# A change to a kernel

A Trainium2 kernel in raw Bass. Each change is traced through the code before it is run; then its result is given, and at the end why.

## The inputs

From the reference program:

~~~python
kernel_name = 'mk_perceiver_d1_seqx_r8_48fa9b'
~~~

The reference program's inputs, by name, type and shape:

~~~text
x: float32 [1, 128, 256]
ctx_2048: float32 [1, 2048, 256]
mask_BxS2_bk0: bool [1, 2048]
L0_xattn_norm_w: float32 [256]
L0_xattn_wq: float32 [256, 256]
L0_xattn_wk: float32 [256, 256]
L0_xattn_wv: float32 [256, 256]
L0_xattn_wo: float32 [256, 256]
L0_xattn_wg: float32 [256, 256]
L0_attn_Wq: float32 [256, 256]
L0_attn_Wk: float32 [256, 256]
L0_attn_Wv: float32 [256, 256]
L0_attn_Wo: float32 [256, 256]
L0_attn_bo: float32 [256]
L0_attn_lq1: float32 [8]
L0_attn_lq2: float32 [8]
L0_attn_lk1: float32 [8]
L0_attn_lk2: float32 [8]
L0_ffn_gate_weight: float32 [8, 256]
L0_ffn_gate_up_proj: float32 [8, 1024, 256]
L0_ffn_down_proj: float32 [8, 256, 512]
~~~

## The kernel

This version passes the check below. Parts that the changes do not touch are left out, as marked.

~~~python
from contextlib import ExitStack
import numpy as np
import concourse.bass as bass
from concourse import mybir
F32 = mybir.dt.float32
F32R = mybir.dt.float32r
U8 = mybir.dt.uint8
ALU = mybir.AluOpType
ACT = mybir.ActivationFunctionType
AX = mybir.AxisListType
# ... lines 11 to 16 stand in the diff
PAIRS = NH // 2
ROWS = 2 * HD * 3
ONES_ROW, MASK_ROW = ROWS, ROWS + 1
KROWS = ROWS + 2
BANK = 512
KCH = S // BANK
KRING = 5
KB = S // P
HALF = 2 * BANK
# ... lines 26 to 34 left out
E, I = 8, 512
IC = I // P
# ... lines 37 to 67 left out
def perceiver_layer(nc, x, ctxT, mask2, cst, norm_w, wk, wv, wqg, wo, wqkv, wo2, bo, lams, wr, wgu, wdn, out):
    with ExitStack() as ctx:
        def sb(name, shape, dt=F32):
            return ctx.enter_context(nc.sbuf_tensor(name, shape, dt))
        def sem(name):
            return ctx.enter_context(nc.semaphore(name))
# ... lines 74 to 79 left out
        ctx_hi = at("ctx_hi", [P, KC, S], 32, F32R)
        ctx_lo = at("ctx_lo", [P, KC, S], 48, F32R)
# ... lines 82 to 85 left out
        probs = [at(f"probs{i}", [P, BANK], kib) for i, kib in enumerate((128, 130, 132, 134, 150, 158))]
# ... lines 87 to 90 left out
        gu_w = [at(f"gate_up{e}", [P, KC, 2 * I], gu_at[e]) for e in range(E)]
        gu_lo = [at(f"gate_up_lo{e}", [P, KC, 2 * I], gu_at[e], F32R) for e in range(E)]
        gu_hi = [at(f"gate_up_hi{e}", [P, KC, 2 * I], gu_at[e] + 8, F32R) for e in range(E)]
        dn_w = [at(f"down{e}", [P, IC, C], dn_at[e]) for e in range(E)]
        dn_lo = [at(f"down_lo{e}", [P, IC, C], dn_at[e], F32R) for e in range(E)]
        dn_hi = [at(f"down_hi{e}", [P, IC, C], dn_at[e] + 4, F32R) for e in range(E)]
# ... lines 97 to 102 left out
        th = at("th", [P, 2, I], 148)
        h_hi, h_lo = at("h_hi", [P, 2, I], 152, F32R), at("h_lo", [P, 2, I], 156, F32R)
        cs = sb("cs", [P, C_ALL])
        ident = cs[:, C_ID:C_ID + P]
        nw = sb("nw", [P, KC])
# ... lines 108 to 114 stand in the diff
        warm, power = sb("warm", [P, P]), sb("power", [P, 1])
        stat, mv, rstd = sb("stat", [P, 1, 6]), sb("mv", [P, 1, 2]), sb("rstd", [P, 3])
        junk, h2 = sb("junk", [P, C]), sb("h2", [P, C])
        xnT = sb("xnT", [P, KC, T])
        gate = sb("gate", [P, C])
        part_max, row_max = sb("part_max", [P, NPIECE]), sb("row_max", [P, 2, ONES_ROW + 1])
        acc_s = sb("acc_s", [P, PAIRS, T])
        den, rden = sb("den", [P, NH]), sb("rden", [P, NH])
        wo_hi, wo_lo, wo2_hi, wo2_lo = wk_hi, wk_lo, wv_hi, wv_lo
        o1 = sb("o1", [P, NH, HD])
        o1f = o1[:].rearrange("p h d -> p (h d)")
        oT_hi, oT_lo = sb("oT_hi", [P, KC, T], F32R), sb("oT_lo", [P, KC, T], F32R)
        x1b = sb("x1b", [P, C])
        x1T_hi, x1T_lo = sb("x1T_hi", [P, KC, T], F32R), sb("x1T_lo", [P, KC, T], F32R)
        qd, kd, vd = sb("qd", [P, D2, SUB]), sb("kd", [P, D2 - POOL_D, SUB]), sb("vd", [P, NH, HD])
        xsum, msq, qscale = sb("xsum", [P, 2]), sb("msq", [P, 2]), sb("qscale", [P, 1])
        half_rstd, half_var = sb("half_rstd", [P, 1]), sb("half_var", [P, 1])
        smax, ssum, srec = sb("smax", [P, SUB]), sb("ssum", [P, SUB]), sb("srec", [P, SUB])
        dif, dif1 = sb("dif", [P, NH, NH]), sb("dif1", [P, NH, NH])
# ... lines 134 to 146 stand in the diff
        ld_dn = [sem(f"loaded_down{e}") for e in range(E)]
        kst_loaded = [sem(f"kstack_loaded{p}") for p in range(PAIRS)]
        out_saved = sem("out_saved")
        vchain, achain, pchain = sem("vector_chain"), sem("scalar_chain"), sem("pool_chain")
        warm_in = sem("warm_in")
        wk_split, wv_split = sem("wk_split"), sem("wv_split")
        ctx_hi_done, ctx_lo_done = sem("ctx_hi_done"), sem("ctx_lo_done")
        kproj, k_hi_done, k_lo_done = sem("k_projected"), sem("k_hi_done"), sem("k_lo_done")
        vproj, v_kept = sem("v_projected"), sem("v_kept")
# ... lines 156 to 158 left out
        xn_ready, xT_ready, xT_kept = sem("xn_ready"), sem("xT_ready"), sem("xT_kept")
# ... lines 160 to 165 left out
        oT_ready, oT_kept, wo_done = sem("oT_ready"), sem("oT_kept"), sem("wo_done")
        k_again, sums_open = sem("keys_for_pool_projected"), sem("score_sums_opened")
        qkv_done, q2_kept, v2_kept = sem("qkv_done"), sem("q2_kept"), sem("v2_kept")
        pool_part, pool_dif, pool_pv = sem("score_part_by_pool"), sem("diff_part_by_pool"), sem("pv_part_by_pool")
# ... lines 170 to 175 stand in the diff
        shifted_ready, sexp = sem("shifted_ready"), sem("scores_exp")
        dif_ready, pv_part, pv_done = sem("diff_ready"), sem("pv_part"), sem("pv_done")
        root_kept = sem("root_kept")
        sq_done, uT_kept, ssq_done, u_turned = sem("square_done"), sem("uT_kept"), sem("sum_of_squares"), sem("u_turned")
        logit_done, lg_ready, lex_done = sem("logits_done"), sem("logits_ready"), sem("logits_exp")
        gu_done, th_done = sem("gate_up_done"), sem("tanh_done")
        h_done, h_turned, x2T_rest = sem("hidden_done"), sem("hidden_turned"), sem("x2T_rest_kept")
# ... lines 183 to 186 left out
        y_done, out_ready = sem("down_done"), sem("out_ready")
        block = ctx.enter_context(nc.Block())
        def acc_place(p):
            return (6, slice(0, T)) if p == PAIRS - 1 else (6 + p // 4, slice((p % 4) * T, (p % 4 + 1) * T))
# ... lines 191 to 196 left out
        @block.sync
        def _(sp):
            def load(dst, src, name):
                sp.dma_start(dst, src).then_inc(ld[name], 16)
# ... lines 201 to 207 stand in the diff
            load(cs[:], cst, "cst")
            load_context(3)
            load(wqg_s[:], wqg, "wqg")
            load(nw[:], norm_w, "nw")
            load(mask_u8[ONES_ROW:MASK_ROW + 1, :], mask2, "mask")
            load(wv_s[:], wv, "wv")
            load(wo_s[:], wo, "wo")
            load(wo2_s[:], wo2, "wo2")
            def load_stack(p):
                m, own = p // 4, slice(32 * (p % 4), 32 * (p % 4) + 32)
                for part, tile in enumerate((k_hi, k_hi, k_lo)):
                    sp.dma_start(stack(p)[32 * part:32 * part + 32].bitcast(F32),
# ... lines 220 to 225 left out
            load(wqkv_s[:], wqkv, "wqkv")
            for dst, src in ((bo_s, bo), (lam_s, lams), (wr_s, wr)):
                load(dst[:], src, "small")
# ... lines 229 to 232 left out
            sp.wait_ge(vproj, KB)
# ... lines 234 to 256 left out
            sp.wait_ge(out_ready, 1)
            sp.dma_start(out, x2[:]).then_inc(out_saved, 16)
            sp.wait_ge(out_saved, 16)
        @block.scalar
        def _(act):
            for kc, loaded in ((0, ld_ctx[0]), (1, ld_first)):
                act.dma_start(ctx_raw[:, kc, 0:BANK], ctxT[:, kc, 0:BANK]).then_inc(loaded, 16)
            act.wait_ge(warm_in, 1)
            nc.scalar.activation(warm_out[:], warm[:, 0:1], ACT.Copy).then_inc(achain, 1)
            def context_hi(i):
                sl = slice(i * BANK, (i + 1) * BANK)
                act.wait_ge(ld_ctx[i], 16)
                for kc in range(KC):
                    if i == 0 and kc == 1:
                        act.wait_ge(ld_first, 16)
                    nc.scalar.activation(ctx_hi[:, kc, sl], ctx_raw[:, kc, sl], ACT.Copy).then_inc(ctx_hi_done, 1)
            def key_hi(i):
                ch, m = divmod(i, 2)
                act.wait_ge(kproj, i + 1)
# ... lines 276 to 294 left out
            act.wait_ge(ctx_lo_done, KC * KCH)
            act.wait_ge(ctx_hi_done, KC * KCH)
            for kb in range(KB):
                if kb == KB - 1:
                    keep_max(0)
                act.wait_ge(vproj, kb + 1)
# ... lines 301 to 303 left out
            def keep_heads(half):
                act.wait_ge(oT_ready, half + 1)
                nc.scalar.activation(oT_hi[:, half, :], ps[:, 3, half * T:(half + 1) * T], ACT.Copy).then_inc(oT_kept, 1)
# ... lines 307 to 316 left out
            def gate_up_hi(e, parts=range(KC)):
                act.wait_ge(ld_gu[e], 16)
                for kc in parts:
                    nc.scalar.activation(gu_hi[e][:, kc, :], gu_w[e][:, kc, :], ACT.Copy).then_inc(gu_hi_done, 1)
# ... lines 321 to 347 left out
            nc.scalar.activation(warm_out[:], warm[:, 0:1], ACT.Sqrt).then_inc(achain, 1)
# ... lines 349 to 356 left out
            nc.scalar.activation(oT_hi[:], ps[:, 1, 0:C].rearrange("p (c t) -> p c t", c=KC), ACT.Copy).then_inc(oT_kept, 1)
            act.wait_ge(achain, 2)
            nc.scalar.activation(warm_out[:], warm[:, 0:1], ACT.Exp).then_inc(achain, 1)
# ... lines 360 to 377 left out
            for e in range(E):
# ... lines 379 to 381 left out
                if 2 <= e + 2 < E:
# ... lines 383 to 386 left out
        def _(pool):
            chain = [0]
            def link(ins):
                chain[0] += 1
                ins.then_inc(pchain, 1)
                pool.wait_ge(pchain, chain[0])
            nc.gpsimd.memset(warm[:], 0.0).then_inc(warm_in, 1)
# ... lines 394 to 396 left out
            def root(col, src, scale, eps):
                link(nc.gpsimd.tensor_scalar(rstd[:, col:col + 1], src, scale, eps, ALU.mult, ALU.add))
                nc.gpsimd.tensor_tensor(rstd[:, col:col + 1], rstd[:, col:col + 1], power[:],
                                        ALU.pow).then_inc(rstd_ready, 1)
            def const_rows(p):
                r = slice(ONES_ROW, KROWS)
                nc.gpsimd.tensor_scalar(stack(p)[r], mask_u8[r, :], cs[r, C_KS:C_KS + 1], cs[r, C_KB:C_KB + 1],
                                        ALU.mult, ALU.add).then_inc(kst_const, 1)
                pool.wait_ge(kst_const, p + 1)
            pool.wait_ge(var_ready, 1)
# ... lines 407 to 414 stand in the diff
            pool.wait_ge(q_rows, 1)
            pool.wait_ge(ld["mask"], 16)
            pool.wait_ge(ld["cst"], 16)
            const_rows(0)
            const_rows(1)
            pool.wait_ge(ctx_lo_done, KC * KCH)
            pool.wait_ge(ctx_hi_done, KC * KCH)
# ... lines 422 to 426 left out
            def split(n, name, w, hi, lo):
                pool.wait_ge(ld[name], 16)
                link(nc.gpsimd.tensor_copy(hi, w[:]))
                nc.gpsimd.tensor_tensor(lo, w[:], hi.bitcast(F32), ALU.subtract).then_inc(w_split, 1)
                pool.wait_ge(w_split, n)
            pool.wait_ge(kproj, 2 * KCH)
            split(1, "wo", wo_s, wo_hi[:], wo_lo[:])
            pool.wait_ge(vproj, KB)
# ... lines 435 to 441 stand in the diff
                        pool.wait_ge(gu_hi_done, KC * (e - POOL_HI) + kc + 1)
                    nc.gpsimd.tensor_tensor(gu_lo[e][:, kc, :], gu_w[e][:, kc, :], gu_hi[e][:, kc, :].bitcast(F32),
                                            ALU.subtract).then_inc(gu_lo_done, 1)
            def down_lo(e):
                pool.wait_ge(dn_hi_done, e + 1)
                nc.gpsimd.tensor_tensor(dn_lo[e][:], dn_w[e][:], dn_hi[e][:].bitcast(F32),
                                        ALU.subtract).then_inc(dn_lo_done, 1)
            for e in range(POOL_HI):
                pool.wait_ge(ld_gu[e], 16)
                for kc in range(KC):
                    nc.gpsimd.tensor_copy(gu_hi[e][:, kc, :], gu_w[e][:, kc, :]).then_inc(gu_hi_pool, 1)
# ... lines 453 to 460 left out
            def product(half, d):
                rows = slice(half * NH, (half + 1) * NH)
                return nc.gpsimd.tensor_tensor(prod[d][:, half * BANK:(half + 1) * BANK].rearrange("p (a b) -> p a b", a=NH),
                                               qd[:, d, rows].unsqueeze(2).broadcast_to([P, NH, SUB]),
                                               kd[:, d - POOL_D, :].unsqueeze(1).broadcast_to([P, NH, SUB]), ALU.mult)
            pool.wait_ge(q2_kept, 2)
            product(1, 5).then_inc(pool_part, 1)
            for half in range(2):
                cols = slice(half * BANK, (half + 1) * BANK)
                link(product(half, 6))
                link(product(half, 7))
                nc.gpsimd.tensor_tensor(prod[6][:, cols], prod[6][:, cols], prod[7][:, cols], ALU.add).then_inc(pool_part, 1)
            gate_up_lo(5)
            pool.wait_ge(srec_ready, 1)
            nc.gpsimd.tensor_tensor(dif[:], shifted[:, 0:NH, 0:NH],
                                    srec[:, 0:NH].unsqueeze(2).broadcast_to([P, NH, NH]), ALU.mult).then_inc(pool_dif, 1)
# ... lines 477 to 483 left out
            weighted(10, prod[2][:, 0:BANK]).then_inc(pool_pv, 1)
            weighted(12, prod[2][:, BANK:2 * BANK]).then_inc(pool_pv, 1)
            weighted(14, prod[3][:, 0:BANK]).then_inc(pool_pv, 1)
# ... lines 487 to 495 left out
            for e in range(4, E):
                down_lo(e)
        @block.tensor
        def _(pe):
            def split_product(dst, a_hi, a_lo, b_hi, b_lo, ready=lambda n, kc: None):
                for n, (a, b) in enumerate(((a_hi, b_hi), (a_lo, b_hi), (a_hi, b_lo))):
                    for kc in range(KC):
                        ready(n, kc)
                        last = nc.tensor.matmul(dst, a(kc), b(kc), start=(kc == 0 and n == 0),
                                                stop=(kc == KC - 1 and n == 2))
                return last
            def key_projection(i):
                ch, m = divmod(i, 2)
                def ready(n, kc):
                    if m == 0 and n == 0:
# ... lines 511 to 518 stand in the diff
                rows, keys = slice(m * P, (m + 1) * P), slice(ch * BANK, (ch + 1) * BANK)
                split_product(ps[:, i % KRING, :],
                              lambda kc: wk_hi[:, kc, rows], lambda kc: wk_lo[:, kc, rows],
                              lambda kc: ctx_hi[:, kc, keys], lambda kc: ctx_lo[:, kc, keys],
                              ready).then_inc(kproj, 1)
            def value_projection(kb):
                if kb == 0:
                    pe.wait_ge(wv_split, 1)
                    pe.wait_ge(k_hi_done, KRING)
                    pe.wait_ge(k_lo_done, KRING)
                if kb == 1:
                    pe.wait_ge(g_kept, 1)
                if kb >= 2:
                    pe.wait_ge(v_kept, kb - 1)
# ... lines 533 to 539 stand in the diff
                return last
            def project(dst, lhs, w, cols):
# ... lines 542 to 551 stand in the diff
                return last
            def keep_clock(n, bank=0, a=ident):
                for _ in range(n):
                    nc.tensor.matmul(ps[:, bank, 0:P], a, a, start=True, stop=True)
            def max_piece(a):
# ... lines 557 to 570 left out
                for n in range(2):
                    keys = slice(half * HALF + n * BANK, half * HALF + (n + 1) * BANK)
                    last = nc.tensor.matmul(ps[:, 2 * (a % 2) + n, :], qstack[0:KROWS, p, j, :], stack(p)[0:KROWS, keys],
# ... lines 574 to 601 left out
            def weigh(g):
# ... lines 603 to 606 left out
                for n in range(2):
                    kb = 2 * c + n
                    for j in range(2):
                        row = 32 * (2 * j + n)
                        last = nc.tensor.matmul(ps[row:row + VW, *acc_place(p)],
                                                vals[:, kb, 2 * p + j, :], probs[g % PT][:, (2 * n + j) * T:(2 * n + j + 1) * T],
# ... lines 613 to 622 stand in the diff
            key_projection(4)
            pe.wait_ge(xT_kept, 1)
            pe.wait_ge(ld["wqg"], 16)
            project(ps[:, 5, :], xnT, wqg_s, slice(0, 2 * C)).then_inc(qg_proj, 1)
            key_projection(5)
            key_projection(6)
# ... lines 629 to 634 left out
            key_projection(7)
# ... lines 636 to 642 left out
            def sum_keys(first, end):
                for p in range(first, end):
# ... lines 645 to 665 left out
            def score_until(first, end):
                for g in range(first, end):
# ... lines 668 to 687 left out
            keep_clock(3, 4)
            pe.wait_ge(oT_kept, 2)
            project_split(ps[:, 2, 0:C], oT_hi, oT_lo, wo_hi, wo_lo, slice(0, C), (oT_rest, 2)).then_inc(wo_done, 1)
            open_sum(1).then_inc(sums_open, 1)
# ... lines 692 to 698 stand in the diff
                project_split(ps[:, bank, 0:C], x1T_hi, x1T_lo, wqkv_hi, wqkv_lo,
                              slice(n * C, (n + 1) * C), (x1T_rest, 1)).then_inc(qkv_done, 1)
                if n == 1:
                    project_split(ps[:, 2, 0:POOL_COLS], x1T_hi, x1T_lo, wqkv_hi, wqkv_lo,
                                  slice(2 * C - POOL_COLS, 2 * C)).then_inc(k_again, 1)
            def add_score(half, sem, count, buf, last=False):
                pe.wait_ge(sem, count)
                return nc.tensor.matmul(ps[:, 6 + half, :], ident, prod[buf][:, half * BANK:(half + 1) * BANK],
# ... lines 707 to 718 left out
            keep_clock(18)
            def add_heads(sem, count, src, first=False, last=False):
                pe.wait_ge(sem, count)
                for h in range(2):
                    for c in range(KC):
                        ins = nc.tensor.matmul(ps[:, 6 + c, 0:T], src[:, h * C + c * P:h * C + (c + 1) * P], ident,
                                               is_transpose=True, start=first and h == 0, stop=last and h == 1)
                return ins
            add_heads(pv_part, 1, prod[0][:, 0:BANK], first=True)
            add_heads(pool_pv, 1, prod[2][:, 0:BANK])
            add_heads(pv_part, 2, prod[0][:, BANK:2 * BANK])
            add_heads(pv_part, 3, prod[1][:, 0:BANK])
            add_heads(pool_pv, 2, prod[2][:, BANK:2 * BANK])
            add_heads(pv_part, 4, prod[1][:, BANK:2 * BANK])
            add_heads(pv_part, 5, prod[4][:, 0:BANK])
            add_heads(pool_pv, 3, prod[3][:, 0:BANK], last=True).then_inc(pv_done, 1)
            keep_clock(3, 3)
# ... lines 736 to 739 left out
            for c in (1, 0):
                pe.wait_ge(sq_done, 2 - c)
                last = nc.tensor.matmul(ps[:, 4, c * 8:(c + 1) * 8], sq[:, c, :], cs[:, C_HEAD:C_ALL], start=True, stop=True)
            last.then_inc(ssq_done, 1)
# ... lines 744 to 757 stand in the diff
                for n, part in enumerate((x2T_hi, x2T_lo)):
                    for kc in range(KC):
                        last = nc.tensor.matmul(ps[:, 1, 0:E], part[:, kc, :].bitcast(F32), wr_s[:, kc, :],
                                                start=(n == 0 and kc == 0), stop=(n == 1 and kc == KC - 1))
                last.then_inc(logit_done, 1)
            def gate_up(e):
                pe.wait_ge(gu_lo_done, KC * (e + 1))
                if e >= 2:
# ... lines 766 to 774 stand in the diff
                if e >= 2:
                    pe.wait_ge(h_lo_done, e - 1)
                for ic in range(IC):
                    last = nc.tensor.transpose(ps[:, 2 + e % 2, ic * T:(ic + 1) * T], th[:, e % 2, ic * P:(ic + 1) * P],
                                               ident)
                last.then_inc(h_turned, 1)
            def down(e, first=0, end=3):
                for n, (a, b) in enumerate(((h_hi, dn_hi), (h_hi, dn_lo), (h_lo, dn_hi))):
                    if not first <= n < end:
                        continue
                    if n == 0:
                        pe.wait_ge(h_hi_done, e + 1)
                        pe.wait_ge(dn_hi_done, e + 1)
                    if n == 1:
                        pe.wait_ge(dn_lo_done, e + 1)
                    if n == 2:
                        pe.wait_ge(h_lo_done, e + 1)
                    for ic in range(IC):
                        last = nc.tensor.matmul(ps[:, 0, 0:C], a[:, e % 2, ic * T:(ic + 1) * T], b[e][:, ic, :],
                                                start=(e == 0 and n == 0 and ic == 0),
                                                stop=(e == E - 1 and n == 2 and ic == IC - 1))
                if end == 3:
                    last.then_inc(y_done, 1)
            gate_up(0)
            for e in range(E - 1):
                gate_up(e + 1)
# ... lines 801 to 809 stand in the diff
            chain = [0]
            def link(ins):
# ... lines 812 to 821 stand in the diff
                    dve.wait_ge(ctx_hi_done, KC * i + kc + 1)
                    nc.vector.tensor_tensor(ctx_lo[:, kc, sl], ctx_raw[:, kc, sl], ctx_hi[:, kc, sl].bitcast(F32),
                                            ALU.subtract).then_inc(ctx_lo_done, 1)
            def key_rest(i):
                ch, m = divmod(i, 2)
                dve.wait_ge(k_hi_done, i + 1)
                sl = slice(ch * BANK, (ch + 1) * BANK)
                nc.vector.tensor_tensor(k_lo[:, m, sl], ps[:, i % KRING, :], k_hi[:, m, sl].bitcast(F32),
                                        ALU.subtract).then_inc(k_lo_done, 1)
            def add_and_sum(out, a, b, n):
                link(nc.vector.tensor_tensor_reduce(out=out, in0=a, in1=b, scale=1.0, scalar=0.0, op0=ALU.add, op1=ALU.add,
                                                    accum_out=xsum[:, n:n + 1]))
            def centre(out, src, n):
                return nc.vector.scalar_tensor_tensor(out, xsum[:, n:n + 1].broadcast_to([P, C]), -1.0 / C, src,
                                                      ALU.mult, ALU.add)
            def mean_square(src, n):
                nc.vector.tensor_tensor_reduce(out=junk[:], in0=src, in1=src, scale=1.0 / C, scalar=0.0, op0=ALU.mult,
                                               op1=ALU.add, accum_out=msq[:, n:n + 1]).then_inc(var_ready, 1)
            def moments(n, src):
                link(nc.vector.bn_stats(stat[:, n, :], src))
                nc.vector.bn_aggr(mv[:, n, :], stat[:, n, :]).then_inc(var_ready, 1)
            context_rest(0)
            dve.wait_ge(ld["x"], 16)
# ... lines 845 to 849 left out
            nc.vector.tensor_scalar(h2[:], xs[:], mv[:, 0, 0:1], rstd[:, 0:1], ALU.subtract,
                                    ALU.mult).then_inc(xn_ready, 1)
# ... lines 852 to 854 left out
            dve.wait_ge(ld["nw"], 16)
# ... lines 856 to 864 left out
            def query_stacks(half):
# ... lines 866 to 868 left out
                for j in range(2):
                    nc.vector.tensor_scalar(qneg[0:ROWS, j, pairs], qp, cs[0:ROWS, C_S0 + j:C_S0 + j + 1], None,
                                            ALU.mult).then_inc(vchain, 1)
                chain[0] += 2
                dve.wait_ge(vchain, chain[0])
                for j in range(2):
                    nc.vector.scalar_tensor_tensor(qstack[0:ROWS, pairs, j, :], qp, cs[0:ROWS, C_M0 + j:C_M0 + j + 1],
                                                   qneg[0:ROWS, j, pairs].bitcast(F32), ALU.mult,
                                                   ALU.add).then_inc(q_kept, 1)
# ... lines 878 to 893 left out
            def normalise(half):
                hs = slice(8 * half, 8 * half + 8)
                dve.wait_ge(z_ready, half + 1)
                z = ps[:, 0, half * C:(half + 1) * C].rearrange("p (h w) -> p h w", h=8)
                link(nc.vector.tensor_scalar(den[:, hs], z[:, :, HD], 1e-30, None, ALU.max))
                link(nc.vector.reciprocal(rden[:, hs], den[:, hs]))
                nc.vector.tensor_tensor(o1[:, hs, :], z[:, :, 0:HD], rden[:, hs].unsqueeze(2).broadcast_to([P, 8, HD]),
                                        ALU.mult).then_inc(o_ready, 1)
            def keep_rest(half):
                dve.wait_ge(oT_kept, half + 1)
                nc.vector.tensor_tensor(oT_lo[:, half, :], ps[:, 3, half * T:(half + 1) * T],
                                        oT_hi[:, half, :].bitcast(F32), ALU.subtract).then_inc(oT_rest, 1)
            for a in range(NPIECE):
                reduce_piece(a)
                if a == 7:
                    dve.wait_ge(g_kept, 1)
                    link(nc.vector.tensor_scalar(gate[:], gate[:], 0.5, 0.5, ALU.mult, ALU.add))
                if a == 9:
                    dve.wait_ge(ld["small"], 48)
                    for n in range(2):
                        nc.vector.tensor_tensor_reduce(out=junk[:, n * D2:(n + 1) * D2], in0=lam_s[:, 2 * n, :],
                                                       in1=lam_s[:, 2 * n + 1, :], scale=1.0, scalar=0.0, op0=ALU.mult,
                                                       op1=ALU.add, accum_out=lsum[:, n:n + 1]).then_inc(lam_in, 1)
# ... lines 917 to 922 stand in the diff
            dve.wait_ge(weighed, CHUNKS)
            nc.vector.tensor_copy(acc_s[:, 7, :], ps[:, 6, 0:T]).then_inc(acc_kept, 1)
            keep_rest(0)
            dve.wait_ge(lam_exp, 1)
            link(nc.vector.tensor_scalar(nlam[:], lexp[:, 1:2], lexp[:, 0:1], LAM_INIT, ALU.subtract, ALU.subtract))
            normalise(1)
            keep_rest(1)
            dve.wait_ge(wo_done, 1)
            link(nc.vector.tensor_tensor(ps[:, 2, 0:C], ps[:, 2, 0:C], gate[:], ALU.mult))
            x1 = ps[:, 2, C:2 * C]
            add_and_sum(x1, ps[:, 2, 0:C], xs[:], 0)
            centre(x1c[:], x1, 0).then_inc(xn_ready, 1)
            dve.wait_ge(xn_ready, 2)
            mean_square(x1c[:], 0)
            def rest(lo, hi, bank, kept, count, done):
# ... lines 938 to 949 stand in the diff
                rows = slice(half * NH, (half + 1) * NH)
                return nc.vector.tensor_tensor(dst.rearrange("p (a b) -> p a b", a=NH),
                                               qd[:, d, rows].unsqueeze(2).broadcast_to([P, NH, SUB]),
                                               ps[:, 5, d * SUB:(d + 1) * SUB].unsqueeze(1).broadcast_to([P, NH, SUB]),
                                               ALU.mult)
            def part(half, d):
                return prod[d][:, half * BANK:(half + 1) * BANK]
            def pair_of_products(half, d, bank):
                own = part(half, d + 1)
                product(half, d, ps[:, bank, :]).then_inc(vchain, 1)
                product(half, d + 1, own).then_inc(vchain, 1)
                chain[0] += 2
                dve.wait_ge(vchain, chain[0])
                nc.vector.tensor_tensor(own, ps[:, bank, :], own, ALU.add).then_inc(dve_part, 1)
            def scores_products():
                dve.wait_ge(sums_open, 1)
                product(0, 0, ps[:, 6, :]).then_inc(dve_part, 1)
                for d in (1, 2, 5):
                    product(0, d, part(0, d)).then_inc(dve_part, 1)
                product(1, 0, ps[:, 7, :]).then_inc(dve_part, 1)
                product(1, 1, part(1, 1)).then_inc(dve_part, 1)
# ... lines 971 to 973 left out
                product(1, 4, part(1, 4)).then_inc(dve_part, 1)
            def softmax_shift(half):
# ... lines 976 to 981 left out
                nc.vector.scalar_tensor_tensor(shifted[:, rows, :], sc, FMAX,
                                               smax[:, rows].unsqueeze(2).broadcast_to([P, NH, SUB]),
                                               ALU.min, ALU.subtract).then_inc(shifted_ready, 1)
# ... lines 985 to 998 left out
            nc.vector.tensor_tensor(dif[:], dif[:], dif1[:], ALU.add).then_inc(dif_ready, 1)
            dve.wait_ge(dif_ready, 1)
            dve.wait_ge(v2_kept, 1)
            def weighted(h, dst):
                heads = slice(h, h + 2)
                return nc.vector.tensor_tensor(
                    dst.rearrange("p (h a d) -> p h a d", h=2, a=NH),
                    dif[:, :, heads].rearrange("p a h -> p h a").unsqueeze(3).broadcast_to([P, 2, NH, HD]),
                    ps[:, 1, h * HD:(h + 2) * HD].rearrange("p (h d) -> p h d", h=2).unsqueeze(2)
                    .broadcast_to([P, 2, NH, HD]), ALU.mult)
            weighted(0, prod[0][:, 0:BANK]).then_inc(pv_part, 1)
            weighted(2, prod[0][:, BANK:2 * BANK]).then_inc(pv_part, 1)
            weighted(4, prod[1][:, 0:BANK]).then_inc(pv_part, 1)
            weighted(6, prod[1][:, BANK:2 * BANK]).then_inc(pv_part, 1)
            weighted(8, prod[4][:, 0:BANK]).then_inc(pv_part, 1)
# ... lines 1014 to 1018 left out
            dve.wait_ge(root_kept, 1)
            link(nc.vector.reciprocal(rms[:], rms[:]))
            nc.vector.scalar_tensor_tensor(o1[:], ps[:, 0, 0:C].rearrange("p (h d) -> p h d", h=NH), rstd[:, 1:2],
                                           rms[:].unsqueeze(2).broadcast_to([P, NH, HD]), ALU.mult,
# ... lines 1023 to 1033 stand in the diff
            dve.wait_ge(logit_done, 1)
            link(nc.vector.tensor_scalar(lg[:], ps[:, 1, 0:E], rstd[:, 2:3], None, ALU.mult))
            link(nc.vector.tensor_reduce(lmax[:], lg[:], AX.X, ALU.max))
            nc.vector.tensor_scalar(lex[:], lg[:], lmax[:, 0:1], None, ALU.subtract).then_inc(lg_ready, 1)
            mine, other = lg[:].unsqueeze(2).broadcast_to([P, E, E]), lg[:].unsqueeze(1).broadcast_to([P, E, E])
            link(nc.vector.tensor_tensor(rk[:], other, mine, ALU.is_gt))
            link(nc.vector.tensor_tensor(rk2[:], other, mine, ALU.is_equal))
            link(nc.vector.tensor_tensor(rk2[:], rk2[:], cs[:, C_TRI:C_HEAD].rearrange("p (i j) -> p i j", i=E), ALU.mult))
            link(nc.vector.tensor_tensor(rk[:], rk[:], rk2[:], ALU.add))
            link(nc.vector.tensor_reduce(rank[:], rk[:], AX.X, ALU.add))
            dve.wait_ge(lex_done, 1)
            link(nc.vector.scalar_tensor_tensor(wsel[:], rank[:], 2.0, lex[:], ALU.is_lt, ALU.mult))
            link(nc.vector.tensor_reduce(wsum[:, 0:1], wsel[:], AX.X, ALU.add))
            link(nc.vector.reciprocal(wsum[:, 1:2], wsum[:, 0:1]))
            link(nc.vector.tensor_scalar(wsel[:], wsel[:], wsum[:, 1:2], half_var[:, 0:1], ALU.mult, ALU.mult))
            def hidden(e):
                own = th[:, e % 2, :]
                dve.wait_ge(th_done, e + 1)
                link(nc.vector.scalar_tensor_tensor(own, own, 1.0, ps[:, 4 + e % 2, :], ALU.add, ALU.mult))
                nc.vector.scalar_tensor_tensor(own, own, wsel[:, e:e + 1], ps[:, 6 + e % 2, :], ALU.mult,
                                               ALU.mult).then_inc(h_done, 1)
            def hidden_lo(e):
                dve.wait_ge(h_hi_done, e + 1)
                nc.vector.tensor_tensor(h_lo[:, e % 2, :], ps[:, 2 + e % 2, :], h_hi[:, e % 2, :].bitcast(F32),
                                        ALU.subtract).then_inc(h_lo_done, 1)
            hidden(0)
            for e in range(E):
                if e + 1 < E:
# ... lines 1062 to 1068 stand in the diff
def kernel(**inputs):
    import concourse.bacc as _bacc
    from concourse.bass_utils import run_bass_kernel_spmd as _run
    a = {k: np.asarray(v) for k, v in inputs.items()}
    sub = np.arange(C).reshape(NH, D2, 2).transpose(1, 2, 0).reshape(-1)
    wqkv = np.concatenate([_turned(a["L0_attn_Wq"], sub), _turned(a["L0_attn_Wk"], sub), _turned(a["L0_attn_Wv"])], axis=2)
# ... lines 1075 to 1077 left out
    arrays = {
        "x": a["x"][0],
        "ctxT": _turned(a["ctx_2048"][0]),
        "mask2": np.broadcast_to(a["mask_BxS2_bk0"], (2, S)),
        "cst": constants(),
        "norm_w": a["L0_xattn_norm_w"].reshape(KC, P).T,
        "wk": _turned(a["L0_xattn_wk"]),
        "wv": _turned(a["L0_xattn_wv"]),
        "wqg": np.concatenate([_turned(a["L0_xattn_wq"]), _turned(a["L0_xattn_wg"])], axis=2),
        "wo": _turned(a["L0_xattn_wo"]),
        "wqkv": wqkv,
        "wo2": _turned(a["L0_attn_Wo"]),
        "bo": np.broadcast_to(a["L0_attn_bo"], (P, C)),
        "lams": np.broadcast_to(lams, (P, 4, D2)),
# ... lines 1092 to 1105 left out
~~~

## The check

Each version is built for the chip and then run in the instruction-level simulator with its race detector on. The run must end, and the outputs must be finite and agree with the reference within bounds. A version can fail by a data race, a semaphore race, a deadlock, NaN or inf, wrong values, a read of memory that it has not written, or a refusal by the build. The simulator fills memory that was never written with NaN and refuses most reads of bytes that still belong to an earlier tile. The race detector takes semaphore waits and drains, with what follows from them, as order. Queue order serves between TensorE's matmuls and transposes, except in the row-tile case below; on another engine it does not order a compute instruction's write after an earlier compute instruction's read, whatever the distance. It also counts as data races, when nothing orders them, two engines on one PSUM bank and 32-partition quadrant, reads included; two matmuls from different row tiles of one tiling mode into one bank and quadrant; and two Pool instructions in which different Q7 cores both read or both write the same 16 partitions, the cores being counted from each operand's start partition. A wait on an engine's compute instruction covers its earlier compute instructions. Most reads of SBUF or PSUM bytes last written under another tensor's name are refused, padding included.

## Change 1, to the kernel above

~~~diff
--- before.py
+++ after.py
@@ -11,6 +11,7 @@
 P = 128
 T = 128
 C = 256
+CM = C + 2
 KC = C // P
 S = 2048
 NH, HD = 16, 16
@@ -108,7 +109,7 @@
         xs = sb("xs", [P, C])
         mask_u8 = sb("mask_u8", [P, S], U8)
         wk_s, wk_hi, wk_lo = sb("wk_s", [P, KC, C]), sb("wk_hi", [P, KC, C], F32R), sb("wk_lo", [P, KC, C], F32R)
-        wv_s, wv_hi, wv_lo = sb("wv_s", [P, KC, C]), sb("wv_hi", [P, KC, C], F32R), sb("wv_lo", [P, KC, C], F32R)
+        wv_s, wv_hi, wv_lo = sb("wv_s", [P, KC, C]), sb("wv_hi", [P, KC, CM], F32R), sb("wv_lo", [P, KC, CM], F32R)
         wo_s, wo2_s = sb("wo_s", [P, KC, C]), sb("wo2_s", [P, KC, C])
         bo_s, lam_s, wr_s = sb("bo_s", [P, C]), sb("lam_s", [P, 4, D2]), sb("wr_s", [P, KC, E])
         warm_out = sb("warm_out", [P, 1])
@@ -134,13 +135,14 @@
         lsum, lexp, nlam = sb("lsum", [P, 2]), sb("lexp", [P, 2]), sb("nlam", [P, 1])
         sq, uT, rms = sb("sq", [P, KC, T]), sb("uT", [P, KC, T]), sb("rms", [P, NH])
         x2 = sb("x2", [P, C])
+        wo2_mean, bo_mean, x2_mean = sb("wo2_mean", [P, KC]), sb("bo_mean", [P, 1]), sb("x2_mean", [P, 1])
         x2T_hi, x2T_lo = x1T_hi, x1T_lo
         x1c = x2c = h2
         lg, rk, rk2 = sb("lg", [P, E]), sb("rk", [P, E, E]), sb("rk2", [P, E, E])
         rank, lmax, lex, wsel, wsum = sb("rank", [P, E]), sb("lmax", [P, 1]), sb("lex", [P, E]), sb("wsel", [P, E]), sb("wsum", [P, 2])
         ps = ctx.enter_context(nc.psum_tensor("ps", [P, 8, BANK], F32))
         ld = {n: sem("loaded_" + n) for n in
-              ("x", "cst", "wk", "wv", "wqg", "nw", "mask", "wo", "wqkv", "wo2", "small")}
+              ("x", "cst", "wk", "wk_rest", "wv", "wqg", "nw", "mask", "wo", "wqkv", "wo2", "small")}
         ld_ctx = [sem(f"loaded_ctx{i}") for i in range(KCH)]
         ld_first = sem("loaded_ctx0_second_half")
         ld_gu = [sem(f"loaded_gate_up{e}") for e in range(E)]
@@ -170,6 +172,7 @@
         srec_ready, qscale_ready = sem("softmax_scale_ready"), sem("query_scale_ready")
         half_rstd_ready = sem("half_rstd_ready")
         w_split = sem("late_weights_split")
+        wo2_mean_split = sem("wo2_mean_split")
         oT_rest, x1T_rest = sem("oT_rest_kept"), sem("x1T_rest_kept")
         lam_in, lam_exp = sem("lambda_in"), sem("lambda_exp")
         dve_part, s_done = sem("score_part"), sem("scores_done")
@@ -201,7 +204,8 @@
             def load_context(i):
                 sl = slice(i * BANK, (i + 1) * BANK)
                 sp.dma_start(ctx_raw[:, :, sl], ctxT[:, :, sl]).then_inc(ld_ctx[i], 16)
-            load(wk_s[:], wk, "wk")
+            load(wk_s[:, 0, :], wk[:, 0, :], "wk")
+            load(wk_s[:, 1, :], wk[:, 1, :], "wk_rest")
             load_context(1)
             load(xs[:], x, "x")
             load_context(2)
@@ -407,8 +411,8 @@
             root(0, mv[:, 0, 1:2], 1.0 + RMS_EPS, LN_EPS * RMS_EPS)
             pool.wait_ge(rstd_ready, 1)
             pool.wait_ge(ld["wv"], 16)
-            link(nc.gpsimd.tensor_copy(wv_hi[:], wv_s[:]))
-            nc.gpsimd.tensor_tensor(wv_lo[:], wv_s[:], wv_hi[:].bitcast(F32), ALU.subtract).then_inc(wv_split, 1)
+            link(nc.gpsimd.tensor_copy(wv_hi[:, :, 0:C], wv_s[:]))
+            nc.gpsimd.tensor_tensor(wv_lo[:, :, 0:C], wv_s[:], wv_hi[:, :, 0:C].bitcast(F32), ALU.subtract).then_inc(wv_split, 1)
             pool.wait_ge(wv_split, 1)
             link(nc.gpsimd.memset(qstack[ONES_ROW:KROWS, :, :, :].bitcast(F32), 1.0))
             nc.gpsimd.memset(qstack[ONES_ROW:ONES_ROW + 1, :, :, :].bitcast(F32), 0.0).then_inc(q_rows, 1)
@@ -435,7 +439,7 @@
             for p in range(4, PAIRS):
                 const_rows(p)
             split(2, "wqkv", wqkv_s, wqkv_hi[:], wqkv_lo[:])
-            split(3, "wo2", wo2_s, wo2_hi[:], wo2_lo[:])
+            split(3, "wo2", wo2_s, wo2_hi[:, :, 0:C], wo2_lo[:, :, 0:C])
             def gate_up_lo(e, parts=range(KC)):
                 for kc in parts:
                     if e >= POOL_HI:
@@ -511,8 +515,6 @@
                         pe.wait_ge(ctx_hi_done, KC * ch + kc + 1)
                     if m == 0 and n == 2:
                         pe.wait_ge(ctx_lo_done, KC * ch + kc + 1)
-                    if i == 0 and n == 1 and kc == 0:
-                        pe.wait_ge(wk_split, 2)
                 if i >= KRING:
                     pe.wait_ge(k_hi_done, i - KRING + 1)
                     pe.wait_ge(k_lo_done, i - KRING + 1)
@@ -533,7 +535,7 @@
                 keys = slice(kb * P, (kb + 1) * P)
                 split_product(ps[:, 4 + kb % 2, 0:C],
                               lambda kc: ctx_hi[:, kc, keys], lambda kc: ctx_lo[:, kc, keys],
-                              lambda kc: wv_hi[:, kc, :], lambda kc: wv_lo[:, kc, :]).then_inc(vproj, 1)
+                              lambda kc: wv_hi[:, kc, 0:C], lambda kc: wv_lo[:, kc, 0:C]).then_inc(vproj, 1)
             def turn(bank, src):
                 for kc in range(KC):
                     last = nc.tensor.transpose(ps[:, bank, kc * T:(kc + 1) * T], src[:, kc * P:(kc + 1) * P], ident)
@@ -542,10 +544,12 @@
                 for kc in range(KC):
                     last = nc.tensor.matmul(dst, lhs[:, kc, :], w[:, kc, cols], start=(kc == 0), stop=(kc == KC - 1))
                 return last
-            def project_split(dst, hi, lo, w_hi, w_lo, cols, lo_ready=None):
+            def project_split(dst, hi, lo, w_hi, w_lo, cols, lo_ready=None, between=None):
                 for n, (a, w) in enumerate(((hi, w_hi), (hi, w_lo), (lo, w_hi))):
                     if n == 2 and lo_ready is not None:
                         pe.wait_ge(*lo_ready)
+                    if n == 2 and between is not None:
+                        between()
                     for kc in range(KC):
                         last = nc.tensor.matmul(dst, a[:, kc, :], w[:, kc, cols], start=(n == 0 and kc == 0),
                                                 stop=(n == 2 and kc == KC - 1))
@@ -613,10 +617,34 @@
                                                 start=(c == 0), stop=(c == KB // 2 - 1), skip_group_check=True)
                 last.then_inc(weighed, 1)
             pe.wait_ge(warm_in, 1)
-            keep_clock(16, 7, warm[:])
+            keep_clock(13, 7, warm[:])
+            def first_key_projections():
+                keys = slice(0, BANK)
+                def part(m, w, c, kc, first=False, last=False):
+                    return nc.tensor.matmul(ps[:, m, :], w[:, kc, m * P:(m + 1) * P], c[:, kc, keys], start=first, stop=last)
+                pe.wait_ge(ctx_hi_done, 1)
+                for m in range(2):
+                    part(m, wk_hi, ctx_hi, 0, first=True)
+                pe.wait_ge(wk_split, 2)
+                for m in range(2):
+                    part(m, wk_lo, ctx_hi, 0)
+                pe.wait_ge(wk_split, 3)
+                pe.wait_ge(ctx_hi_done, 2)
+                part(0, wk_hi, ctx_hi, 1)
+                pe.wait_ge(wk_split, 4)
+                part(0, wk_lo, ctx_hi, 1)
+                pe.wait_ge(ctx_lo_done, 1)
+                part(0, wk_hi, ctx_lo, 0)
+                part(1, wk_hi, ctx_hi, 1)
+                part(1, wk_lo, ctx_hi, 1)
+                part(1, wk_hi, ctx_lo, 0)
+                pe.wait_ge(ctx_lo_done, 2)
+                part(0, wk_hi, ctx_lo, 1, last=True).then_inc(kproj, 1)
+                part(1, wk_hi, ctx_lo, 1, last=True).then_inc(kproj, 1)
             pe.wait_ge(wk_split, 1)
-            for i in range(4):
-                key_projection(i)
+            first_key_projections()
+            key_projection(2)
+            key_projection(3)
             pe.wait_ge(xn_ready, 1)
             pe.wait_ge(ld["cst"], 16)
             turn(7, h2).then_inc(xT_ready, 1)
@@ -692,7 +720,7 @@
             keep_clock(2)
             pe.wait_ge(xn_ready, 2)
             turn(3, x1c).then_inc(xT_ready, 1)
-            keep_clock(4)
+            keep_clock(3)
             pe.wait_ge(w_split, 2)
             pe.wait_ge(xT_kept, 2)
             for n, bank in ((0, 4), (1, 5), (2, 1)):
@@ -744,14 +772,15 @@
             keep_clock(6, 3)
             pe.wait_ge(o_ready, 3)
             turn(1, o1f).then_inc(oT_ready, 1)
-            keep_clock(4, 3)
+            keep_clock(3, 3)
             pe.wait_ge(w_split, 3)
             pe.wait_ge(oT_kept, 3)
-            project_split(ps[:, 2, 0:C], oT_hi, oT_lo, wo2_hi, wo2_lo, slice(0, C), (oT_rest, 3)).then_inc(wo_done, 1)
-            keep_clock(5)
+            pe.wait_ge(wo2_mean_split, 2)
+            project_split(ps[:, 2, 0:CM], oT_hi, oT_lo, wo2_hi, wo2_lo, slice(0, CM), (oT_rest, 3)).then_inc(wo_done, 1)
+            keep_clock(3)
             pe.wait_ge(xn_ready, 3)
             turn(3, x2c).then_inc(xT_ready, 1)
-            keep_clock(4)
+            keep_clock(3)
             pe.wait_ge(xT_kept, 3)
             def logits():
                 pe.wait_ge(ld["small"], 48)
@@ -766,9 +795,8 @@
                     pe.wait_ge(h_done, e - 1)
                 for half in range(2):
                     last = project_split(ps[:, 4 + 2 * half + e % 2, :], x2T_hi, x2T_lo, gu_hi[e], gu_lo[e],
-                                         slice(half * I, (half + 1) * I), (x2T_rest, 1))
-                    if e == 0 and half == 0:
-                        logits()
+                                         slice(half * I, (half + 1) * I), (x2T_rest, 1),
+                                         logits if e == 0 and half == 0 else None)
                 last.then_inc(gu_done, 1)
             def turn_hidden(e):
                 pe.wait_ge(h_done, e + 1)
@@ -801,9 +829,9 @@
                 turn_hidden(e)
                 if e >= 1:
                     down(e - 1)
-            down(E - 2, end=2)
+            down(E - 2, end=1)
             turn_hidden(E - 1)
-            down(E - 2, first=2)
+            down(E - 2, first=1)
             down(E - 1)
         @block.vector
         def _(dve):
@@ -812,10 +840,12 @@
                 chain[0] += 1
                 ins.then_inc(vchain, 1)
                 dve.wait_ge(vchain, chain[0])
-            dve.wait_ge(ld["wk"], 16)
-            nc.vector.tensor_copy(wk_hi[:], wk_s[:]).then_inc(wk_split, 1)
-            dve.wait_ge(wk_split, 1)
-            nc.vector.tensor_tensor(wk_lo[:], wk_s[:], wk_hi[:].bitcast(F32), ALU.subtract).then_inc(wk_split, 1)
+            for kc, name in enumerate(("wk", "wk_rest")):
+                dve.wait_ge(ld[name], 16)
+                nc.vector.tensor_copy(wk_hi[:, kc, :], wk_s[:, kc, :]).then_inc(wk_split, 1)
+                dve.wait_ge(wk_split, 2 * kc + 1)
+                nc.vector.tensor_tensor(wk_lo[:, kc, :], wk_s[:, kc, :], wk_hi[:, kc, :].bitcast(F32),
+                                        ALU.subtract).then_inc(wk_split, 1)
             def context_rest(i):
                 sl = slice(i * BANK, (i + 1) * BANK)
                 for kc in range(KC):
@@ -917,6 +947,16 @@
                 if a == 23:
                     dve.wait_ge(weighed, CHUNKS // 2)
                     nc.vector.tensor_copy(acc_s[:, 0:4, :], ps[:, 6, :].rearrange("p (c t) -> p c t", c=4)).then_inc(acc_kept, 1)
+            dve.wait_ge(ld["wo2"], 16)
+            link(nc.vector.tensor_reduce(wo2_mean[:], wo2_s[:], AX.X, ALU.add))
+            link(nc.vector.tensor_scalar(wo2_mean[:], wo2_mean[:], 1.0 / C, None, ALU.mult))
+            mean2 = wo2_mean[:].unsqueeze(2).broadcast_to([P, KC, 2])
+            nc.vector.tensor_copy(wo2_hi[:, :, C:CM], mean2).then_inc(wo2_mean_split, 1)
+            dve.wait_ge(wo2_mean_split, 1)
+            nc.vector.tensor_tensor(wo2_lo[:, :, C:CM], mean2, wo2_hi[:, :, C:CM].bitcast(F32),
+                                    ALU.subtract).then_inc(wo2_mean_split, 1)
+            link(nc.vector.tensor_reduce(bo_mean[:], bo_s[:], AX.X, ALU.add))
+            link(nc.vector.tensor_scalar(bo_mean[:], bo_mean[:], 1.0 / C, None, ALU.mult))
             dve.wait_ge(weighed, CHUNKS - 8)
             nc.vector.tensor_copy(acc_s[:, 4:7, :], ps[:, 7, 0:3 * T].rearrange("p (c t) -> p c t", c=3)).then_inc(acc_kept, 1)
             normalise(0)
@@ -938,12 +978,13 @@
                 dve.wait_ge(kept, count)
                 nc.vector.tensor_tensor(lo[:], ps[:, bank, 0:C].rearrange("p (c t) -> p c t", c=KC),
                                         hi[:].bitcast(F32), ALU.subtract).then_inc(done, 1)
-            nc.vector.tensor_tensor(x1b[:], x1, bo_s[:], ALU.add).then_inc(vchain, 1)
-            chain[0] += 1
             rest(x1T_lo, x1T_hi, 3, xT_kept, 2, x1T_rest)
             dve.wait_ge(rstd_ready, 2)
             nc.vector.tensor_scalar(qscale[:], rstd[:, 1:2], rstd[:, 1:2], D2 ** -0.5, ALU.mult,
                                     ALU.mult).then_inc(qscale_ready, 1)
+            link(nc.vector.scalar_tensor_tensor(x2_mean[:], xsum[:, 0:1], 1.0 / C, bo_mean[:], ALU.mult, ALU.add))
+            nc.vector.scalar_tensor_tensor(x1b[:], x1, x2_mean[:, 0:1], bo_s[:], ALU.subtract, ALU.add).then_inc(vchain, 1)
+            chain[0] += 1
             dve.wait_ge(q2_kept, 1)
             dve.wait_ge(qkv_done, 2)
             def product(half, d, dst):
@@ -1023,11 +1064,12 @@
                                            ALU.mult).then_inc(o_ready, 1)
             rest(oT_lo, oT_hi, 1, oT_kept, 3, oT_rest)
             dve.wait_ge(wo_done, 2)
-            add_and_sum(x2[:], ps[:, 2, 0:C], x1b[:], 1)
-            centre(x2c[:], x2[:], 1).then_inc(xn_ready, 1)
+            nc.vector.scalar_tensor_tensor(x2c[:], ps[:, 2, 0:C], ps[:, 2, C:C + 1], x1b[:], ALU.subtract,
+                                           ALU.add).then_inc(xn_ready, 1)
             dve.wait_ge(xn_ready, 3)
             mean_square(x2c[:], 1)
             rest(x2T_lo, x2T_hi, 3, xT_kept, 3, x2T_rest)
+            link(nc.vector.tensor_tensor(x2_mean[:], x2_mean[:], ps[:, 2, C:C + 1], ALU.add))
             dve.wait_ge(rstd_ready, 3)
             nc.vector.tensor_scalar(half_rstd[:], rstd[:, 2:3], 0.5, None, ALU.mult).then_inc(half_rstd_ready, 1)
             link(nc.vector.tensor_scalar(half_var[:], rstd[:, 2:3], rstd[:, 2:3], 0.5, ALU.mult, ALU.mult))
@@ -1062,7 +1104,8 @@
                     hidden(e + 1)
                 hidden_lo(e)
             dve.wait_ge(y_done, E)
-            nc.vector.tensor_tensor(x2[:], x2[:], ps[:, 0, 0:C], ALU.add).then_inc(out_ready, 1)
+            nc.vector.scalar_tensor_tensor(x2[:], x2c[:], x2_mean[:, 0:1], ps[:, 0, 0:C], ALU.add,
+                                           ALU.add).then_inc(out_ready, 1)
 def _turned(w, rows=slice(None)):
     w = np.asarray(w)[rows]
     return np.ascontiguousarray(w.T.reshape(-1, P, w.shape[0]).transpose(1, 0, 2))
~~~

### Trace

1. Hunks in diff order.
- `CM = C + 2` = 258.
- `wv_hi`, `wv_lo` (aliased as `wo2_hi`, `wo2_lo`) widen to `[P, KC, CM]`.
- New `wo2_mean`, `bo_mean`, `x2_mean`, and semaphores `wk_rest`, `wo2_mean_split`.
- The SP load of `wk` is cut in two.
- Pool's splits of wv and wo2, and the value projection, name columns `0:C`.
- `key_projection` loses its `wk_split` wait.
- `project_split` gains `between`.
- `first_key_projections` replaces projections 0 and 1 (banks 0 and 1). `keep_clock` counts shrink.
- The wo2 projection covers 258 columns of bank 2.
- `logits` (bank 1) moves inside the first half of `gate_up(0)`.
- `down(E - 2)` is cut after pass 0 instead of after pass 1.
- DVE splits wk per `kc`, forms the means, moves `x1b` to after `qscale`, forms `x2c` directly from bank 2, and changes the output sum.

2. wk split. DVE takes `kc` 0: waits `wk` 16, copy raises `wk_split` to 1, waits `2 * kc + 1` = 1, subtract raises it to 2. For `kc` 1: waits `wk_rest` 16, copy gives 3, waits 3, subtract gives 4. PE waits 1 before the hi(0) products, 2 before lo(0), 3 before hi(1), 4 before lo(1). Each read has its own count. Does a later `key_projection` miss the removed wait? PE has already passed 4, so it does not.

3. `first_key_projections`. For m = 0 the products are hi·hi0, lo·hi0, hi·hi1, lo·hi1, hi·lo0, hi·lo1: six, the first with `start`, the last with `stop`. For m = 1 there are the same six. Two groups are open at once, but in banks 0 and 1, so neither `first_mm` clears the other's bits; the zero region is one bank, as the Trainium skill's PSUM page states. `ctx_hi_done` 1 and 2 and `ctx_lo_done` 1 and 2 precede the matching reads. `kproj` goes to 1 and then 2 as bank 0 and then bank 1 finish. `key_projection(2)` has ch = 1, m = 0 and waits for its own context counts. ACT's `key_hi(0)` reads bank 0 only after every bank 0 matmul. This closes.

4. Widened weights. Who writes columns 256 and 257 before PE reads them? DVE: `tensor_copy(wo2_hi[:, :, C:CM], mean2)` raises `wo2_mean_split` to 1, and the subtract into `wo2_lo` raises it to 2. PE has `pe.wait_ge(wo2_mean_split, 2)` as well as `w_split` 3 for columns 0:256. The value projection reads only `0:C`, so no earlier reader of the new columns exists. `wo2_s` is guarded by `ld["wo2"]`, and `bo_s` by the `ld["small"]` 48 wait at piece 9. The in-place scaling steps are linked. The output `ps[:, 2, 0:CM]` is 258 fp32, inside one bank of 512.

5. Bank 2 now receives columns 256 and 257 from the wo2 projection, while `x1 = ps[:, 2, C:2 * C]` lives from column 256. Is x1 still needed then? Its last read is the `x1b` instruction, which DVE issues long before the o1 product that raises `o_ready` to 3, and PE waits for that 3. A wait on an engine's compute instruction covers its earlier compute instructions, so this overlap closes.

6. The moved read of x1 needs the other writers of bank 2. DVE's new order is:
`rest(x1T_lo, x1T_hi, 3, xT_kept, 2, x1T_rest)`, then `dve.wait_ge(rstd_ready, 2)`, `qscale`, the linked `x2_mean`, then
`nc.vector.scalar_tensor_tensor(x1b[:], x1, x2_mean[:, 0:1], bo_s[:], ...)`.
So the read of bank 2 now follows the increment of `x1T_rest`. Before the change the `x1b` add stood ahead of `rest`, so `x1T_rest` covered it.

7. Does PE write bank 2 in that window? In the qkv loop, with banks 4, 5, 1, the n = 1 trip also runs
`project_split(ps[:, 2, 0:POOL_COLS], x1T_hi, x1T_lo, wqkv_hi, wqkv_lo, slice(2 * C - POOL_COLS, 2 * C)).then_inc(k_again, 1)`.
The waits before it are `xn_ready` 2, `w_split` 2, `xT_kept` 2, and `(x1T_rest, 1)` inside the n = 0 and n = 1 projections. The k_again call has no `lo_ready` of its own. `xn_ready` 2 comes from `centre`, before `rest`. Nothing here waits for `qscale_ready`, `vchain`, or any DVE instruction later than `rest`.

8. Could an order run the other way, DVE waiting for PE before `x1b`? DVE waits `qkv_done` 2 only after `x1b`; `rstd_ready` 2 comes from Pool after `mean_square`. Neither makes `x1b` follow k_again. So DVE's read of bank 2 columns 256 to 511 and PE's write of bank 2 columns from 0, both over all 128 partitions, are unordered. Disjoint columns do not help: the Trainium skill's PSUM page says two engines on one bank and quadrant collide even at different addresses. The check counts exactly that as a data race.

9. Does timing keep them apart? DVE must still wait for Pool's square root, then run `qscale`, `x2_mean` and `x1b`. PE after `x1T_rest` has only the tail of n = 0 and the n = 1 products before k_again. The two lie close, and in any case the race rule asks for order through semaphores, of which there is none.

10. Remaining places. `logits` runs after the `x2T_rest` wait, because `lo_ready` precedes `between()`; it writes bank 1, while the open group is in bank 4. DVE's last bank 1 read before that write, in `rest(oT_lo, ...)`, precedes `x2T_rest`. `down(6, first=1)` still ends with `end == 3`, so `y_done` reaches 8; `turn_hidden(7)` writes bank 3 and waits `h_lo_done` 6, so no cycle forms.

11. `x2c` takes one PSUM tensor, a PSUM pointer scalar and an SBUF tensor; the PSUM page says pointer scalars do not count towards the single PSUM tensor input. The algebra holds: x1b carries x1 − mean(x1) − mean(bo) + bo, `ps[:, 2, C]` is the mean of the projection, and the last sum adds `x2_mean` back.

12. Weighing. The arithmetic, semaphore counts and initialisation close. One fault stands: the `x1b` read of PSUM bank 2 was moved behind `x1T_rest`, the only semaphore that kept it ahead of the k_again write to bank 2. The missing order holds on every schedule, so the forecast is a data race in the form of a PSUM bank conflict.

Verdict before the run: it fails with a data race (chance of passing: 4 in 100).

### Result

The version failed with a data race.

~~~text
PsumBankConflict: PSUM bank conflict (core 0): DVE READ(ps) and the earlier PE WRITE(ps) both use PSUM bank 2, partitions 0-31, and nothing orders them: the earlier instruction is PE instruction #679 and engine DVE is only synchronized with PE instructions through #658.
Prior Instruction I-1687 :  PE Matmult out=[dt.float32@ps_set+1024:[[4096, 128], [1, 96]]] in=[dt.float32r@wqkv_hi_126_set+1184:[[1536, 128], [1, 96]], dt.float32r@x1T_lo_set+128:[[256, 128], [1, 128]]] start_tensor_calc=False stop_tensor_calc=True tile_size=(128, 128) tile_position=(0, 0)  update:S[keys_for_pool_projected]++1
Current Instruction I-2359 : DVE TensorScalarPtr wait:S[vector_chain]>=20 out=[dt.float32@x1b_set:[[256, 128], [1, 256]]] in=[dt.float32@ps_set+1280:[[4096, 128], [1, 256]], dt.float32@x2_mean_set:[[1, 128], [1, 1]], dt.float32@bo_s_set:[[256, 128], [1, 256]]] op0=AluOpType.subtract reverse0=False op1=AluOpType.add reverse1=False apply_transpose=False is_tensor_scalar_addr=False is_scalar_tensor_tensor=True is_tensor_tensor_scan=False negate_second_output=False  update:S[vector_chain]++1
~~~

## Trying a fix

Steps 6 to 8 found this. The message's PE instruction #679, updating `keys_for_pool_projected`, is k_again's write to bank 2; the DVE read into `x1b` is ordered only after PE #658. `x1T_rest` must again follow the `x1b` read, whose inputs are ready before `rest`.

~~~diff
--- before.py
+++ after.py
@@ -979,11 +979,11 @@
                 nc.vector.tensor_tensor(lo[:], ps[:, bank, 0:C].rearrange("p (c t) -> p c t", c=KC),
                                         hi[:].bitcast(F32), ALU.subtract).then_inc(done, 1)
+            link(nc.vector.scalar_tensor_tensor(x2_mean[:], xsum[:, 0:1], 1.0 / C, bo_mean[:], ALU.mult, ALU.add))
+            nc.vector.scalar_tensor_tensor(x1b[:], x1, x2_mean[:, 0:1], bo_s[:], ALU.subtract, ALU.add).then_inc(vchain, 1)
+            chain[0] += 1
             rest(x1T_lo, x1T_hi, 3, xT_kept, 2, x1T_rest)
             dve.wait_ge(rstd_ready, 2)
             nc.vector.tensor_scalar(qscale[:], rstd[:, 1:2], rstd[:, 1:2], D2 ** -0.5, ALU.mult,
                                     ALU.mult).then_inc(qscale_ready, 1)
-            link(nc.vector.scalar_tensor_tensor(x2_mean[:], xsum[:, 0:1], 1.0 / C, bo_mean[:], ALU.mult, ALU.add))
-            nc.vector.scalar_tensor_tensor(x1b[:], x1, x2_mean[:, 0:1], bo_s[:], ALU.subtract, ALU.add).then_inc(vchain, 1)
-            chain[0] += 1
             dve.wait_ge(q2_kept, 1)
             dve.wait_ge(qkv_done, 2)
~~~

PE waits for `x1T_rest` 1 before k_again, and that DVE increment now comes after the `x1b` read, so the bank 2 accesses are ordered. `xsum` and `bo_mean` are already linked. The `vchain` counts keep their order and total, and the added link waits only for DVE itself, so no cycle forms. The remaining risk is a second fault in the rest of the change, such as the late read of bank 2 column 256, which appears ordered. Chance of passing: 90 in 100.

The patched version passed the check.

The pass confirms that this order satisfies the check; the patched version was not run on a chip. It cures the fault: the read of `x1` once more precedes the increment that PE waits for. All of the change stays except the later place of the `x1b` read, and `x1T_rest` now also follows the linked `x2_mean`. A wait by PE before k_again on the increment of the `x1b` read itself would also mend it. The change's other hunks passed together and were not tested alone.

## Why change 1 failed

The deciding rule, in the check and on the Trainium skill's PSUM page, is that two engines on one bank and quadrant conflict, disjoint columns included. Before the change the `x1b` add stood before `rest`, so PE's wait on `x1T_rest` covered it. By that page a chip is harmed if the accesses overlap in time: an error is raised and colliding reads return wrong data. How often they overlap was not measured.

The trace in hindsight. Steps 6 to 8 decided it, and they hold. Step 8's source for the second `rstd_ready` and step 5's claim that `x1b` is the last read of `x1` lean partly on left-out lines. The verdict needs step 8's conclusion that `x1b` does not follow k_again, and the message bears it out: DVE was ordered only after PE #658. It does not need step 5's claim. The patched version keeps every other part of the change, so the doubts closed in steps 2 to 5, 10 and 11 pass this check too. The trace named no second fault, and the run showed none.

To carry over. When a PSUM read is moved past an instruction whose semaphore releases another engine, list that engine's later accesses to the same bank and quadrant, whatever their columns, and find the wait that still orders the read before them.
